# A change to a kernel

A Trainium2 kernel in raw Bass. Each change is traced through the code before it is run; then its result is given, and at the end why.

## The inputs

The reference program's inputs, by name, type and shape:

~~~text
x: float32 [32, 128, 128]
ctx_1024: float32 [32, 77, 128]
L0_xattn_Wq: float32 [128, 128]
L0_xattn_bq: float32 [128]
L0_xattn_Wk: float32 [128, 128]
L0_xattn_bk: float32 [128]
L0_xattn_Wv: float32 [128, 128]
L0_xattn_bv: float32 [128]
L0_xattn_Wo: float32 [128, 128]
L0_xattn_bo: float32 [128]
L0_ffn_Wg: float32 [8, 128]
L0_ffn_W1: float32 [8, 256, 128]
L0_ffn_b1: float32 [8, 256]
L0_ffn_W2: float32 [8, 256, 128]
L0_ffn_b2: float32 [8, 256]
L0_ffn_W3: float32 [8, 128, 256]
L0_ffn_b3: float32 [8, 128]
L1_xattn_Wq: float32 [128, 128]
L1_xattn_bq: float32 [128]
L1_xattn_Wk: float32 [128, 128]
L1_xattn_bk: float32 [128]
L1_xattn_Wv: float32 [128, 128]
L1_xattn_bv: float32 [128]
L1_xattn_Wp: float32 [128, 128]
L1_xattn_bp: float32 [128]
L1_ffn_rW: float32 [128, 8]
L1_ffn_rb: float32 [8]
L1_ffn_W1: float32 [8, 128, 512]
L1_ffn_b1: float32 [8, 512]
L1_ffn_W2: float32 [8, 512, 128]
L1_ffn_b2: float32 [8, 128]
L1_ffn_sW1: float32 [2, 128, 512]
L1_ffn_sb1: float32 [2, 512]
L1_ffn_sW2: float32 [2, 512, 128]
L1_ffn_sb2: float32 [2, 128]
~~~

## The kernel

This version passes the check below. Parts that the changes do not touch are left out, as marked.

~~~python
import numpy as np
import concourse.bass as bass
from concourse import mybir
from contextlib import ExitStack
F32 = mybir.dt.float32
F32R = mybir.dt.float32r
BF16 = mybir.dt.bfloat16
F16 = mybir.dt.float16
I32 = mybir.dt.int32
ALU = mybir.AluOpType
ACT = mybir.ActivationFunctionType
AX = mybir.AxisListType
P = 128
# ... lines 14 to 16 left out
DH = P // H
HG = 4
# ... lines 19 to 23 left out
BLK = 256
# ... lines 25 to 46 left out
GT = 4
# ... lines 48 to 104 left out
NSTILL = max(b for b, (kind, _) in enumerate(ORDER) if kind == "s") + 1
# ... lines 106 to 132 left out
def spread_constants():
    c = np.zeros((P, D_N), np.float32)
    k, f = np.arange(P), np.arange(P)
    for t in range(GT):
# ... lines 137 to 139 left out
                if h // HG == b // 3:
                    at = (t * 6 + b) * 32 + t * HG + h % HG
                    c[r, [at, at + 16]] = 1.0
        src = 32 * (f // 32) + HG * t + f % 32 // DH
        c[:, D_X + t * P:D_X + (t + 1) * P] = k[:, None] == src[None, :]
    return c
def after(eng, sem, count):
    if isinstance(count, int) and count <= 0:
        return
    eng.wait_ge(sem, count)
def live(n):
    return 0 <= n < NGRP
W_K0 = 4
W_Q0 = W_K0 + P
W_HEAD = W_Q0 + P
W_V0 = W_HEAD
W_O0 = W_V0 + P
W_R0 = W_O0 + P
W_Q1 = W_R0 + E
W_K1 = W_Q1 + P
W_V1 = W_K1 + P
W_P1 = W_V1 + P
W_R1 = W_P1 + P
W_N = W_R1 + E
def build(nc, a, out):
    ctx = ExitStack()
    with ctx:
        sems = {}
        def S(name):
            if name not in sems:
                sems[name] = ctx.enter_context(nc.semaphore(name))
            return sems[name]
        def sb(name, shape, dt=F32):
            return ctx.enter_context(nc.sbuf_tensor(name, shape, dt))
        x_sb = sb("x_sb", [P, NT, P])
        xa = sb("xa", [P, NT, TOPK, ROW])
        ids = sb("ids", [P, NPAIR], I32)
        w_all = sb("w_all", [P, NWB * WMAX])
        w_blk = [w_all[:, i * WMAX:(i + 1) * WMAX] for i in range(NWB)]
        w_sh = sb("w_sh", [P, WSC])
        sb2 = sb("sb2", [P, 1])
        cst = sb("cst", [P, K_N])
        wa = sb("wa", [P, W_N])
        wq0, wk0, wv0, wo0 = (wa[:, i:i + P] for i in (W_Q0, W_K0, W_V0, W_O0))
        wq1, wk1, wv1, wp1 = (wa[:, i:i + P] for i in (W_Q1, W_K1, W_V1, W_P1))
        wr = [wa[:, i:i + E] for i in (W_R0, W_R1)]
        qk_col = wa[:, 0:4]
        bias = sb("bias", [P, 6, P])
        rb = sb("rb", [P, E])
        tri = sb("tri", [P, P], BF16)
        pairm = sb("pairm", [P, P], BF16)
        same = sb("same", [P, P], BF16)
# ... lines 192 to 197 stand in the diff
        sm = [sb(f"sm{i}", [P, NCK * P]) for i in range(2)]
        kf4 = sb("kf4", [P, GT * NK])
        rden = sb("rden", [P, P])
        rdx = sb("rdx", [P, GT * P])
        cxm = sb("cxm", [P, 3, GT * H])
        lent = [sb(f"lent{i}", [P, 1024])[:] for i in range(2)]
        lg = sb("lg", [P, NT, E])
        lg2 = sb("lg2", [P, CT, E])
        eqs = sb("eqs", [P, CT, E])
        top = sb("top", [P, TOPK, CT])
        first = sb("first", [P, TOPK, CT])
        high_ = [sb(f"high{i}", [P, CT], I32) for i in range(2)]
        oh = sb("oh", [P, NT, TOPK, E], BF16)
        delta = [sb(f"delta{i}", [P, CT]) for i in range(2)]
        exd = [sb(f"exd{i}", [P, CT]) for i in range(2)]
        wsum = sb("wsum", [P, CT])
        gate = [xa[:, :, c, P + 1:P + 2].rearrange("p t o -> p (t o)") for c in range(TOPK)]
        csum = sb("csum", [P, NCH, P], BF16)
        cnt = sb("cnt", [1, E])
        cnt_i = sb("cnt_i", [1, E], I32)
        til_i = sb("til_i", [1, 2, E], I32)
        til = sb("til", [1, 2, E])
        upto = sb("upto", [1, 2, E, E])
        cum = sb("cum", [1, 2, E])
        excess = sb("excess", [1, 1])
        split = sb("split", [1, E])
        edge = sb("edge", [1, 2, E + 1])
        whole = sb("whole", [1, E])
        base = sb("base", [1, 2, E])
        tail_i = sb("tail_i", [1, E], I32)
        tail = sb("tail", [1, E])
        posn = sb("posn", [P, TOPK * CT, E])
        slot = sb("slot", [P, TOPK * CT])
        slot_i = sb("slot_i", [P, NPAIR], I32)
        inside = sb("inside", [1, 2, NSLOT, E])
        index = sb("index", [1, 2, NSLOT])
        spare = sb("spare", [1, 2, NSLOT])
        e_i = sb("e_i", [1, 3, 2 * NSLOT], I32)
        erow = sb("erow", [1, 3, 2 * NSLOT])
        mark = sb("mark", [1, 1])
        low_i = sb("low_i", [1, len(SETS) * NYB], I32)
        low = sb("low", [1, len(SETS) * NYB])
        pre = sb("pre", [1, len(SETS)])
        until = sb("until", [1, len(SETS)])
        below = sb("below", [1, len(SETS), NYB * NQ])
        xr = [sb(f"xr{i}", [P, 2, ROW]) for i in range(NXR)]
        xT = [sb(f"xT{i}", [P, BLK]) for i in range(2)]
        hg = [sb(f"hg{i}", [P, NC0, BLK]) for i in range(2)]
        hT = [sb(f"hT{i}", [P, NC1, BLK]) for i in range(2)]
        ysb = [sb(f"ysb{i}", [P, 2, P]) for i in range(NYB)]
        xeT_all = sb("xeT_all", [P, NT * P])
        hS = [sb(f"hS{i}", [P, GT * P]) for i in range(4)]
# ... lines 250 to 257 left out
        xn0, xnT0, oT0, xeT0 = lent[0][:, 0:512], lent[0][:, 512:1024], lent[1][:, 0:512], lent[1][:, 512:1024]
# ... lines 259 to 270 left out
        table = sb("table", [1, 1])
        pairs = [ctx.enter_context(nc.psum_tensor(f"pair{i}", [P, 1024], F32)) for i in range(4)]
        bank = [p[:, i * 512:(i + 1) * 512] for p in pairs for i in range(2)]
# ... lines 274 to 302 left out
        def _(sp):
# ... lines 304 to 400 left out
        def _(pool):
# ... lines 402 to 404 left out
            g.memset(ones_row[:], 1.0).then_inc(S("pool_const"), 1)
# ... lines 406 to 413 left out
            def link(ins):
                links[0] += 1
                ins.then_inc(S("pool_link"), 1)
                pool.wait_ge(S("pool_link"), links[0])
            def inverse_std(l, w, name, u):
                pool.wait_ge(S(f"{name}_var"), NGRP * l + u + 1)
                if name == "ln" and l == 0:
                    after(pool, S("xn_ready0"), u)
# ... lines 422 to 442 left out
            def attention0():
                def residual_bias(u):
                    pool.wait_ge(S("xn_ready0"), u + 1)
                    pool.wait_ge(S("bias0_ready"), 1)
                    xg = x_sb[:, GT * u:GT * (u + 1), :]
                    g.tensor_tensor(xg, xg, bias[:, 0, :].unsqueeze(1).to_broadcast([P, GT, P]), ALU.add)\
                        .then_inc(S("x_bias0"), 1)
                def keys(u):
                    pool.wait_ge(S("kf_ready"), u + 1)
                    after(pool, S("s_done"), 2 * GT * (u - 1))
                    for t in range(GT):
                        last = g.tensor_tensor(kblk[u % 2][t].rearrange("p (h k) -> p h k", h=HG),
                                               kf4[:, t * NK:(t + 1) * NK].unsqueeze(1).to_broadcast([P, HG, NK]),
                                               cst[:, K_H4:K_REV].unsqueeze(2).to_broadcast([P, HG, NK]), ALU.mult)
                    last.then_inc(S("kblk_ready"), 1)
                for v in range(-1, NGRP):
# ... lines 459 to 470 left out
                    if v == -1:
                        g.tensor_copy(kvm_all[:].rearrange("p (t c) -> p t c", t=NT)[:, :, P + H:KVC],
                                      cst[:, K_H16:K_H4].unsqueeze(1).to_broadcast([P, NT, H])).then_inc(S("kvm_const"), 1)
                    if live(v - 3):
                        scatter(0, v - 3, 4, 6)
                    if live(v - 2):
                        gate_exp(0, v - 2)
                    if live(v - 3):
                        scatter(0, v - 3, 6, NPS)
                    if live(v - 1):
                        inverse_std(0, 1, "lne", v - 1)
                residual_bias(U_LAST)
                scatter(0, U_LAST - 2, 0, 4)
                inverse_std(0, 1, "lne", U_LAST)
                gate_exp(0, U_LAST - 1)
                scatter(0, U_LAST - 2, 4, NPS)
                scatter(0, U_LAST - 1, 0, 2)
                gate_exp(0, U_LAST)
                scatter(0, U_LAST - 1, 2, NPS)
                scatter(0, U_LAST, 0, NPS)
            def attention1():
                for u in range(-2, NGRP + 2):
                    if live(u + 1):
                        inverse_std(1, 0, "ln", u + 1)
                    if live(u - 2):
                        scatter(1, u - 2, 3, NPS)
                    if live(u - 1):
                        gate_exp(1, u - 1)
                        scatter(1, u - 1, 0, 3)
                    if live(u):
                        inverse_std(1, 1, "lne", u)
            def results(l):
                for u in range(l * NB, (l + 1) * NB):
                    pool.wait_ge(S("y_ready"), u + 1)
                    for t in range(tiles_of(u)):
                        g.indirect_dma_start(y_dram[l], bass.IndirectOffsetOnAxis(
                            ap=xr[u % NXR][:, t, P:P + 1].bitcast(I32), axis=0), ysb[u % NYB][:, t, :], None)\
                            .then_inc(S(f"y_out{u % NYB}"), 16)
            def rows_sorted(l):
                pool.wait_ge(S("xs_padded"), 16 * (l + 1) * E)
                pool.wait_ge(S(f"rows{l}"), TOPK * 16 * NT)
                g.memset(mark[:], 0.0).then_inc(S("sorted"), 1)
            attention0()
            rows_sorted(0)
            results(0)
            attention1()
            rows_sorted(1)
            results(1)
        @block.scalar
        def _(act):
            s_ = nc.scalar
            def first_row(i, n):
                act.dma_start(bias[:, i, :], a[n].partition_broadcast(P)).then_inc(S("bias_in0"), 16)
            act.dma_start(wa[:, 0:W_HEAD], a["wa"][:, 0:W_HEAD]).then_inc(S("head_in"), 16)
            act.dma_start(cst[:], a["cst"]).then_inc(S("cst_in"), 16)
            act.dma_start(wa[:, W_HEAD:W_N], a["wa"][:, W_HEAD:W_N]).then_inc(S("wa_in"), 16)
# ... lines 527 to 533 stand in the diff
            def normed(w, t, dst, src):
                return s_.activation(dst, src, ACT.Identity, bias=nmr4[w][:, t:t + 1], scale=rstd4[w][:, t:t + 1])
            def keep_input(l, u):
                act.wait_ge(S("lne_norm"), NGRP * l + u + 1)
                for t in range(GT):
                    last = normed(1, t, xa[:, GT * u + t, :, 0:P],
                                  x_sb[:, GT * u + t, :].unsqueeze(1).to_broadcast([P, TOPK, P]))
                last.then_inc(S(f"xe_ready{l}"), 1)
            def norm_input(l, u, dst):
# ... lines 543 to 548 stand in the diff
                r = act.value_load(tail_i[0:1, k:k + 1], min_val=0, max_val=(E - 1) * PITCH + NTOK)
                act.dma_start(xs_dram[l][bass.ds(r, P), :], a["pads"][k * P:(k + 1) * P, :]).then_inc(S("xs_padded"), 16)
            def context_values(g):
                act.wait_ge(S("cx_vals"), g + 1)
                copy_out(kvm(g)[0:NK, :, 0:P], bank[2 + g % 2][0:NK, :].rearrange("k (t d) -> k t d", t=GT))\
                    .then_inc(S("cx_v"), 1)
            def context_exp(g):
                act.wait_ge(S("cx_sub"), g + 1)
                s_.activation(cxk[g][0:NK, :], cxk[g][0:NK, :], ACT.Exp).then_inc(S("cx_exp"), 1)
            def attention0():
                def exps(T, gs):
                    for gr in gs:
                        G = NG * T + gr
                        act.wait_ge(S("t_done"), G + 1)
                        after(act, S("pvd_done"), T - 1)
                        after(act, S("pvn_done"), T - 1)
                        n = unit_columns(gr)
                        s_.activation(pT[T % 2][gr][:, 0:n], bank[2 + gr % 2][:, 0:n], ACT.Exp, scale=SCALE)\
                            .then_inc(S("exp_done"), 1)
                def kept_turned(u):
                    act.wait_ge(S("xeT_done0"), u + 1)
                    copy_out(xeT0, bank[kept_bank(u)][:]).then_inc(S("xeT_ready0"), 1)
                def input_turned(u):
                    act.wait_ge(S("xnT_done0"), u + 1)
                    copy_out(xnT0, bank[7][:]).then_inc(S("xnT_ready0"), 1)
                def expanded(u):
                    act.wait_ge(S("rdx_done"), u + 1)
                    copy_out(rdx[:], bank[rdx_bank(u)][:]).then_inc(S("rdx_ready"), 1)
                def key_features(u):
                    act.wait_ge(S("k_done"), u + 1)
                    after(act, S("kblk_ready"), u)
                    s_.activation(kf4[:], bank[7][:, 0:GT * NK], ACT.Identity, bias=qk_col[:, 1:2])\
                        .then_inc(S("kf_ready"), 1)
                def values_kept(u):
                    act.wait_ge(S("v_done"), u + 1)
                    after(act, S("vm_ready"), vm_count(u - 1))
                    if u == 2:
                        act.wait_ge(S("vm_ready_a"), 16 * NVA)
                    copy_out(value_stage(u), bank[7 if u else 5][0:NK, :]).then_inc(S("v_kept"), 1)
                def queries(u):
                    act.wait_ge(S("q_done0"), u + 1)
                    after(act, S("s_done"), 2 * GT * (u - 1))
                    s_.activation(qT4[u % 2][:], bank[7][:], ACT.Identity, bias=qk_col[:, 0:1])\
                        .then_inc(S("qT_ready"), 1)
                def first_values():
                    act.wait_ge(S("v_kept"), 1)
                    blocks = w_all[:, 0:GT * VB].rearrange("p (x c) -> p x c", c=VB // 2)
                    stage = value_stage(0).rearrange("k (x c) -> k x c", c=P // 2)
                    for h, k0, k1, r0, col in value_pieces()[NVP - NVA:]:
                        act.dma_start(blocks[r0:r0 + k1 - k0, :, col:col + DH], stage[k0:k1, :, h * DH:(h + 1) * DH])\
                            .then_inc(S("vm_ready_a"), 16)
                for T in range(-GT, NT):
# ... lines 601 to 617 left out
                    if s == 1 and live(v + 1):
                        norm_input(0, v + 1, xn0)
# ... lines 620 to 639 left out
            def routed(l):
                nc_ = (NC0, NC1)[l]
                bcol = (B0, B1)[l]
                def up(u):
                    k, w, n = u % 2, w_blk[u % NWB], tiles_of(u) * P
                    for c in range(nc_):
                        src = chunk(bank[2 * k + c // 2], c % 2, BLK)[:, 0:n]
                        act.wait_ge(S("up_done"), 2 * u + c // 2 + 1)
                        if l == 0:
                            after(act, S("h_ready"), NC0 * (u - 2) + c + 1)
                            s_.activation(hg[k][:, c, 0:n], src, ACT.Silu, bias=w[:, bcol + c:bcol + c + 1])\
                                .then_inc(S("silu_done"), 1)
                        else:
                            after(act, S("down_done"), u - 1)
                            s_.activation(hT[k][:, c, 0:n], src, ACT.Gelu, bias=w[:, bcol + c:bcol + c + 1])\
# ... lines 655 to 659 left out
            def attention1():
                def gelu(u, k):
                    i = (16 * (u - 1) - 8 + k) // 2
                    if 0 <= i < NC1S * NGRP:
# ... lines 664 to 666 left out
                        s_.activation(hS[i % 4][:], bank[4 + i % 2][:], ACT.Gelu, bias=w_sh[:, col:col + 1])\
# ... lines 668 to 671 left out
                def shared_out(u):
# ... lines 673 to 676 left out
                    s_.activation(yS[u % 2][:], bank[6][:], ACT.Identity, bias=sb2[:], scale=1.0 / NSH)\
                        .then_inc(S("sy_ready"), 1)
                for u in range(-1, NGRP + 2):
# ... lines 680 to 687 left out
                    if live(u):
                        act.wait_ge(S("f_sub"), u + 1)
                        s_.activation(e4, qb4, ACT.Exp).then_inc(S("f_exp"), 1)
# ... lines 691 to 717 left out
        def _(dve):
            v = nc.vector
            links = [0]
            def link(ins):
                links[0] += 1
                ins.then_inc(S("route"), 1)
                dve.wait_ge(S("route"), links[0])
            def choose(l, c, k):
                ts = slice(c * CT, (c + 1) * CT)
                def over_e(ap):
                    return ap.unsqueeze(2).to_broadcast([P, CT, E])
                rev = cst[:, K_REV:K_LE].unsqueeze(1).to_broadcast([P, CT, E])
                if k == 0:
                    after(dve, S("delta"), NCH * l + c)
                    src = lg[:, ts, :]
                else:
                    src = lg2[:]
                    link(v.scalar_tensor_tensor(src, oh[:, ts, 0, :], -BIG, lg[:, ts, :], ALU.mult, ALU.add))
                link(v.reduce_max(top[:, k, :], src, AX.X))
                link(v.tensor_tensor(eqs[:], src, over_e(top[:, k, :]), ALU.is_equal))
# ... lines 738 to 745 left out
            def sums(l, c):
                n = NPS * E
                dve.wait_ge(S("colsum"), NCH * l + c + 1)
                v.tensor_copy(csum[0:n, c, :], rank_bank(l)[0:n, 0:1].to_broadcast([n, P])).then_inc(S("csum"), 1)
# ... lines 750 to 758 left out
            def slots(l, c):
# ... lines 760 to 766 left out
                link(v.tensor_tensor(posn[:, 0:n, :], rank_bank(l)[:, 0:n * E].rearrange("p (c e) -> p c e", e=E),
                                     cst[:, K_BASE:K_N].unsqueeze(1).to_broadcast([P, n, E]), ALU.add))
# ... lines 769 to 776 left out
            def block_list(l):
# ... lines 778 to 783 left out
                link(v.tensor_tensor(upto[:], til[:].unsqueeze(2).to_broadcast([1, 2, E, E]),
# ... lines 785 to 787 left out
                link(v.tensor_tensor(split[:], cum[:, 0, :], excess[:].to_broadcast([1, E]), ALU.min))
                link(v.tensor_tensor(edge[:, 0, 1:E + 1], cum[:, 0, :], split[:], ALU.subtract))
                link(v.tensor_tensor(edge[:, 1, 1:E + 1], cum[:, 1, :], split[:], ALU.add))
                def over_slots(ap):
                    return ap.unsqueeze(2).to_broadcast([1, 2, NSLOT, E])
                link(v.tensor_tensor(index[:], cst[0:1, K_INDEX:K_SPARE].rearrange("p (k i) -> p k i", k=2),
                                     edge[:, :, E:E + 1].to_broadcast([1, 2, NSLOT]), ALU.add))
                link(v.tensor_tensor(inside[:], over_slots(edge[:, :, 0:E]),
                                     index[:].unsqueeze(3).to_broadcast([1, 2, NSLOT, E]), ALU.is_le))
# ... lines 797 to 801 left out
                link(v.tensor_tensor(base[:], cst[0:1, K_BASE:K_N].unsqueeze(1).to_broadcast([1, 2, E]), edge[:, :, 0:E],
# ... lines 803 to 812 left out
            def low_counts(l):
                n = len(SETS)
                link(v.tensor_tensor(until[:], pre[:], edge[:, 0, E - 1:E].to_broadcast([1, n]), ALU.add))
                link(v.tensor_tensor(below[:, :, NSTILL:NB], index[:, 0, ISTILL:NBIG].unsqueeze(1)
                                     .to_broadcast([1, n, NB - NSTILL]),
                                     until[:].unsqueeze(2).to_broadcast([1, n, NB - NSTILL]), ALU.is_lt))
                link(v.reduce_sum(low[:].rearrange("p (i k) -> p i k", i=n),
                                  below[:].rearrange("p i (j k) -> p i k j", k=NYB), AX.X))
                done = cst[0:1, K_DONE + l * NYB:K_DONE + (l + 1) * NYB].unsqueeze(1).to_broadcast([1, n, NYB])
# ... lines 822 to 824 left out
            def routed(l):
# ... lines 826 to 841 left out
                def outputs(u):
# ... lines 843 to 846 left out
                    v.tensor_tensor(y, bank[4 + u % 2][:, 0:n * P].rearrange("p (t d) -> p t d", t=n),
                                    w_blk[u % NWB][:, ycol:ycol + P].unsqueeze(1).to_broadcast([P, n, P]), ALU.add)\
                        .then_inc(S("y_sum"), 1)
                    dve.wait_ge(S("y_sum"), u + 1)
                    v.tensor_tensor(y, y, xr[u % NXR][:, 0:n, P + 1:P + 2].to_broadcast([P, n, P]), ALU.mult)\
# ... lines 852 to 884 left out
            def context_shift(g):
# ... lines 886 to 889 left out
                v.tensor_tensor(heads(cxk[g][0:NK, :]), k, cxm[0:NK, 0, :].unsqueeze(2).to_broadcast([NK, GT * H, DH]),
                                ALU.subtract).then_inc(S("cx_sub"), 1)
            def context_soft(g, step):
# ... lines 893 to 899 left out
                if step == 2:
                    v.tensor_tensor(cx, cx, cxm[0:NK, 2, :].unsqueeze(2).to_broadcast([NK, GT * H, DH]), ALU.mult)\
                        .then_inc(S("cx_soft"), 1)
            def context_kept(g):
# ... lines 904 to 907 left out
                v.tensor_tensor(kv[:, :, :, 0:P], got[:, :, :, 0:P],
                                cst[:, K_BD:K_H16].unsqueeze(1).unsqueeze(1).to_broadcast([P, 2, 2, P]), ALU.mult)
                v.tensor_tensor(kv[:, :, :, P:P + H],
                                cst[:, K_H16:K_H4].unsqueeze(1).unsqueeze(1).to_broadcast([P, 2, 2, H]),
                                got[:, :, :, P:P + 1].to_broadcast([P, 2, 2, H]), ALU.mult).then_inc(S("kvm_ready"), 1)
            def attention0():
                def score(ab):
                    return pairs[0][:].rearrange("q (b c) -> q b c", b=2)[:, :, 0:HG * NK]\
                        .rearrange("q b (h k) -> q b h k", h=HG)
                def score_max(T, ab):
                    dve.wait_ge(S("s_done"), 2 * T + ab + 1)
                    link(v.reduce_max(smax[ab][:].rearrange("q (b h) -> q b h", b=2), score(ab), AX.X))
                def score_sub(T, ab):
                    after(dve, S("t_done"), NG * (T - 1) + 2 * ab + 2)
                    v.tensor_tensor(sm[ab][:, 0:SPAN].rearrange("q (b h k) -> q b h k", b=2, k=NK), score(ab),
                                    smax[ab][:].rearrange("q (b h) -> q b h", b=2).unsqueeze(3)
                                    .to_broadcast([P, 2, HG, NK]), ALU.subtract).then_inc(S("s_sub"), 1)
                def tiles(u):
                    return x_sb[:, GT * u:GT * (u + 1), :]
                def inverse_sums(u):
                    dve.wait_ge(S("pvd_done"), GT * (u + 1))
                    v.reciprocal(rden[:], bank[5][:, 0:P]).then_inc(S("rden"), 1)
                def logits(u):
                    dve.wait_ge(S("logit_done0"), u + 1)
                    v.tensor_copy(lg[:, GT * u:GT * (u + 1), :], bank[logit_bank(u)][:, 0:GT * E].rearrange("p (t e) -> p t e", e=E))\
                        .then_inc(S("lg_ready0"), 1)
                    dve.wait_ge(S("lg_ready0"), u + 1)
                def output(u):
                    dve.wait_ge(S("rdx_ready"), u + 1)
                    dve.wait_ge(S("pvn_done"), GT * (u + 1))
                    v.tensor_tensor(oT0, bank[4][:], rdx[:], ALU.mult).then_inc(S("o_ready0"), 1)
                def residual(u):
                    dve.wait_ge(S("proj_done0"), u + 1)
                    dve.wait_ge(S("x_bias0"), u + 1)
                    v.tensor_tensor(tiles(u), tiles(u), bank[proj_bank(u)][:].rearrange("p (t d) -> p t d", t=GT), ALU.add)\
                        .then_inc(S("x_added0"), 1)
                    dve.wait_ge(S("x_added0"), u + 1)
                def first_window(v_, s):
                    if s == 0 and live(v_ - 3):
                        gates(0, v_ - 3)
                    if s == 1 and live(v_ - 2):
                        logits(v_ - 2)
                    if s == 2 and live(v_ - 2):
                        choose(0, v_ - 2, 0)
                    if s == 3 and live(v_ - 1):
                        residual(v_ - 1)
                def second_window(v_, s):
                    if s == 0 and live(v_ - 3):
                        slots(0, v_ - 3)
                    if s == 0 and live(v_ - 1):
                        inverse_sums(v_ - 1)
                    if s == 1 and live(v_ - 1):
                        output(v_ - 1)
                    if s == 2 and live(v_ - 2):
                        choose(0, v_ - 2, 1)
                    if s == 3 and live(v_ - 2):
                        sums(0, v_ - 2)
                    if s == 3 and live(v_ - 1):
                        moments(0, 1, "lne", v_ - 1)
# ... lines 967 to 972 stand in the diff
                v.memset(ones_b[:], 1.0).then_inc(S("dve_const"), 1)
                link(v.memset(edge[:], 0.0))
                link(v.memset(pre[:], 0.0))
                link(v.memset(below[:], 0.0))
                v.tensor_copy(tri[:], cst[:, K_TRI:K_PAIR]).then_inc(S("dve_const"), 1)
                v.tensor_copy(pairm[:], cst[:, K_PAIR:K_SAME]).then_inc(S("dve_const"), 1)
                v.tensor_copy(same[:], cst[:, K_SAME:K_BD]).then_inc(S("dve_const"), 1)
                dve.wait_ge(S("head_in"), 16)
                v.tensor_copy(rden[:], qk_col[:, 2:3].to_broadcast([P, P])).then_inc(S("bv_wide"), 1)
                dve.wait_ge(S("kvm_const"), 1)
                for T in range(-GT, NT):
                    v_, s = divmod(T, GT)
                    if live(v_):
                        score_max(T, 0)
                        score_sub(T, 0)
                    first_window(v_, s)
                    if live(v_):
                        score_max(T, 1)
                        score_sub(T, 1)
                    second_window(v_, s)
                    if T == -2:
                        dve.wait_ge(S("bv_done"), 1)
                        dve.wait_ge(S("bias_in0"), 32)
                        v.tensor_tensor(bias[:, 0, :], bank[6][:, 0:P], bias[:, 1, :], ALU.add)\
                            .then_inc(S("bias0_ready"), 1)
                inverse_sums(U_LAST)
                gates(0, U_LAST - 2)
                slots(0, U_LAST - 2)
                output(U_LAST)
                v.tensor_copy(rden[:], qk_col[:, 3:4].to_broadcast([P, P])).then_inc(S("bv_wide"), 1)
                residual(U_LAST)
                moments(0, 1, "lne", U_LAST)
                logits(U_LAST - 1)
                choose(0, U_LAST - 1, 0)
                choose(0, U_LAST - 1, 1)
                sums(0, U_LAST - 1)
                context_shift(0)
                gates(0, U_LAST - 1)
                slots(0, U_LAST - 1)
                context_shift(1)
                logits(U_LAST)
                choose(0, U_LAST, 0)
                choose(0, U_LAST, 1)
                sums(0, U_LAST)
                context_shift(2)
                region_tails(0)
                block_list(0)
                context_shift(3)
                gates(0, U_LAST)
                slots(0, U_LAST)
                for g in range(4, NGRP):
# ... lines 1024 to 1034 left out
            def attention1():
                def over_d(ap):
                    return ap.unsqueeze(2).to_broadcast([P, GT * H, DH])
# ... lines 1038 to 1043 left out
                def with_bias(u):
                    dve.wait_ge(S("xn_ready1"), u + 1)
                    v.tensor_tensor(tiles(u), tiles(u), bias[:, 5, :].unsqueeze(1).to_broadcast([P, GT, P]), ALU.add)\
                        .then_inc(S("x_bias1"), 1)
                def query(u):
                    dve.wait_ge(S("q1_done"), u + 1)
                    link(v.tensor_tensor(qb4.rearrange("p (t d) -> p t d", t=GT),
                                         bank[1][:].rearrange("p (t d) -> p t d", t=GT),
                                         bias[:, 2, :].unsqueeze(1).to_broadcast([P, GT, P]), ALU.add))
                    link(v.reduce_max(fmax4[:], heads(qb4), AX.X))
                    v.tensor_tensor(heads(qb4), heads(qb4), over_d(fmax4[:]), ALU.subtract).then_inc(S("f_sub"), 1)
                def logits(u):
                    dve.wait_ge(S("logit_done1"), u + 1)
                    link(v.tensor_tensor(lg[:, GT * u:GT * (u + 1), :],
                                         bank[1][:, 0:GT * E].rearrange("p (t e) -> p t e", e=E),
                                         rb[:].unsqueeze(1).to_broadcast([P, GT, E]), ALU.add))
                def output(u):
                    def by_tile(ap):
                        return ap.rearrange("p (t h d) -> p t h d", t=GT, d=DH)
                    def over(a, b):
                        return frec4[:, :, a:b].unsqueeze(3).to_broadcast([P, GT, H, DH])
# ... lines 1065 to 1128 left out
        def _(pe):
            mm = nc.tensor.matmul
            def one(out_, l_, r_):
                return mm(out_, l_, r_, start=True, stop=True)
            def turn(out_, in_):
                return nc.tensor.transpose(out_, in_, ident)
            oh2 = oh[:].rearrange("p t c e -> p (t c e)")
            def column_sums(l, c):
                n = NPS * E
                pe.wait_ge(S("delta"), NCH * l + c + 1)
                after(pe, S("csum"), NCH * l + c - 1)
                one(rank_bank(l)[0:n, 0:1], oh2[:, c * n:(c + 1) * n], ones_b[:]).then_inc(S("colsum"), 1)
            def ranks(l, c):
                n = NPS * E
                pe.wait_ge(S("csum"), NCH * l + c + 1)
                after(pe, S("slots"), NCH * l + c - 1)
                o_ = rank_bank(l)[:, 0:n]
                mm(o_, tri[:], oh2[:, c * n:(c + 1) * n], start=True, stop=False)
                for k in range(c):
                    mm(o_, csum[0:n, k, :], same[0:n, 0:n], start=False, stop=False)
                mm(o_, csum[0:n, c, :], pairm[0:n, 0:n], start=False, stop=True).then_inc(S("ranks"), 1)
                if c == NCH - 1:
                    for k in range(NCH):
                        last = mm(bank[4 - l][:, 0:E], csum[0:n, k, :], same[0:n, 0:E], start=(k == 0),
                                  stop=(k == NCH - 1))
                    last.then_inc(S("counts"), 1)
            def context_values(g):
                after(pe, S("cx_v"), g - 1)
                for t in range(GT):
                    at = (GT * g + t) * NK
                    last = one(bank[2 + g % 2][0:NK, t * P:(t + 1) * P], ctx_all[:, at:at + NK], wv1)
                last.then_inc(S("cx_vals"), 1)
            def context_keys(g):
                after(pe, S("cx_sub"), g - 1)
                mm(bank[g % 2][0:NK, :], ones_row[:, 0:NK], bias[0:1, 3, :].unsqueeze(1).to_broadcast([1, GT, P]),
                   start=True, stop=False)
                for t in range(GT):
                    at = (GT * g + t) * NK
                    last = mm(bank[g % 2][0:NK, t * P:(t + 1) * P], ctx_all[:, at:at + NK], wk1,
                              start=False, stop=(t == GT - 1))
                last.then_inc(S("cx_keys"), 1)
            def keep_clock(n, b):
                for _ in range(n):
                    one(bank[b][:], ident, cst[:, 0:512])
            def context_product(g):
                pe.wait_ge(S("cx_soft"), g + 1)
                after(pe, S("kvm_ready"), g - 1)
                for t in range(GT):
                    at = t // 2 * 512 + t % 2 * (P + 1)
                    last = one(pairs[2 + g % 2][:, at:at + P + 1], cxk[g][0:NK, t * P:(t + 1) * P],
                               kvm(g)[0:NK, t, 0:P + 1])
                last.then_inc(S("kvp_done"), 1)
# ... lines 1181 to 1190 stand in the diff
                        pe.wait_ge(S("qT_ready"), u + 1)
                        pe.wait_ge(S("kblk_ready"), u + 1)
                    after(pe, S("s_sub"), 2 * T + ab)
                    for i in range(2):
                        r = slice(32 * (2 * ab + i), 32 * (2 * ab + i) + 32)
                        last = one(bank[i][:, 0:HG * NK], tile(qT4[u % 2], t)[r, :], kblk[u % 2][t][r, :])
                    last.then_inc(S("s_done"), 1)
                def turns(T, gs):
                    for gr in gs:
                        G = NG * T + gr
                        pe.wait_ge(S("s_sub"), 2 * T + gr // 2 + 1)
                        after(pe, S("exp_done"), G - 1)
                        for i in range(unit_columns(gr) // P):
                            last = turn(tile(bank[2 + gr % 2], i), tile(sm[gr // 2], 3 * (gr % 2) + i))
                        last.then_inc(S("t_done"), 1)
                def weights_of(T, gr, i):
                    c = chunk_of(3 * (gr % 2) + i)
                    return tile(pT[T % 2][gr // 2 * 2 + c // 3], c % 3)
                def weighted(T):
                    u, t = divmod(T, GT)
                    pe.wait_ge(S("exp_done"), NG * (T + 1))
                    if t == 0:
                        pe.wait_ge(S("vm_ready"), vm_count(u + 1))
                        if u == 0:
                            pe.wait_ge(S("vm_ready_a"), 16 * NVA)
                        after(pe, S("o_ready0"), u)
                    for i in range(3):
                        for gr in range(NG):
                            r = slice(32 * gr, 32 * gr + 32)
                            at = (gr * 3 + i) * 32
                            last = mm(tile(bank[4], t)[r, :], vm(u, t)[:, at:at + 32], weights_of(T, gr, i),
                                      start=(i == 0), stop=(i == 2))
                    last.then_inc(S("pvn_done"), 1)
                def summed(T):
                    u, t = divmod(T, GT)
                    if T == 0:
                        pe.wait_ge(S("dcst_in"), 16)
                    if t == 0:
                        after(pe, S("rden"), u)
                    pe.wait_ge(S("exp_done"), NG * (T + 1))
                    for i in range(3):
                        for gr in range(NG):
                            r = slice(32 * gr, 32 * gr + 32)
                            at = (t * 6 + gr % 2 * 3 + i) * 32
                            last = mm(bank[5][r, 0:P], dcst[:, at:at + 32], weights_of(T, gr, i),
                                      start=(t == 0 and i == 0), stop=(t == GT - 1 and i == 2))
                    last.then_inc(S("pvd_done"), 1)
                def logits(u):
                    pe.wait_ge(S("xeT_ready0"), u + 1)
                    for t in range(GT):
                        last = one(bank[logit_bank(u)][:, t * E:(t + 1) * E], tile(xeT0, t), wr[0])
                    last.then_inc(S("logit_done0"), 1)
                def expand(u):
                    pe.wait_ge(S("rden"), u + 1)
                    if u != U_LAST:
                        after(pe, S("lg_ready0"), u)
                    for t in range(GT):
                        last = one(tile(bank[rdx_bank(u)], t), dcst[:, D_X + t * P:D_X + (t + 1) * P], rden[:])
                    last.then_inc(S("rdx_done"), 1)
                def kept_turned(u):
                    pe.wait_ge(S("xe_ready0"), u + 1)
                    if u != U_LAST:
                        after(pe, S("slots"), u)
                    for t in range(GT):
                        last = turn(tile(bank[kept_bank(u)], t), xa[:, GT * u + t, 0, 0:P])
                    last.then_inc(S("xeT_done0"), 1)
                def keys(u):
                    after(pe, S("qT_ready"), u)
                    if u == 0:
                        pe.wait_ge(S("head_in"), 16)
                    pe.wait_ge(S(f"ctx_in{min(u, NEARLY)}"), 16)
                    one(bank[7][:, 0:GT * NK], wk0, ctx_all[:, u * GT * NK:(u + 1) * GT * NK])\
                        .then_inc(S("k_done"), 1)
                def values(u):
                    pe.wait_ge(S("kf_ready"), u + 1)
                    if u == 0:
                        pe.wait_ge(S("wa_in"), 16)
                    for t in range(GT):
                        at = (GT * u + t) * NK
# ... lines 1270 to 1281 stand in the diff
                def project(u):
                    pe.wait_ge(S("o_ready0"), u + 1)
# ... lines 1284 to 1297 stand in the diff
                        input_turned(v + 1)
                    if s == 3 and live(v - 2):
                        after(pe, S("x_added0"), v)
                        column_sums(0, v - 2)
                    if T > 0 and s > 1:
                        weighted(T - 1)
                    if T > 0 and s == 0:
                        summed(T - 1)
                    if 0 <= T + 1 < NT:
# ... lines 1307 to 1312 stand in the diff
                        summed(T - 1)
                    if s == 0 and live(v - 2):
                        kept_turned(v - 2)
                    if s == 0 and live(v + 1):
                        keys(v + 1)
                    if s == 1 and live(v + 1):
# ... lines 1319 to 1332 stand in the diff
                pe.wait_ge(S("s_sub"), 2 * NT)
                pe.wait_ge(S("bias_in0"), 32)
                context_keys(0)
                kept_turned(U_LAST - 1)
                project(U_LAST)
                logits(U_LAST - 1)
                context_keys(1)
                context_values(0)
                context_values(1)
                column_sums(0, U_LAST - 1)
                ranks(0, U_LAST - 1)
                kept_turned(U_LAST)
                context_values(2)
                logits(U_LAST)
                context_keys(2)
                context_values(3)
                pe.wait_ge(S("slots"), U_LAST)
                column_sums(0, U_LAST)
                ranks(0, U_LAST)
                pe.wait_ge(S("bv_wide"), 2)
                one(bank[5][:, 0:P], rden[:], wp1).then_inc(S("bv_done"), 1)
                for g in range(3, NGRP):
                    context_keys(g)
                    if live(g + 1):
                        context_values(g + 1)
            def routed(l):
                nc_ = (NC0, NC1)[l]
                nu = UP // P
                u0, u1 = l * NB, (l + 1) * NB
                def h_count(u):
                    return NC0 * NB * l + nc_ * (u - u0)
                def turn_x(u):
                    pe.wait_ge(S(f"xr_in{u % NXR}"), 16 * (u // NXR + 1))
                    after(pe, S("xT_ready"), u)
                    for t in range(tiles_of(u)):
                        last = turn(bank[6][:, t * P:(t + 1) * P], xr[u % NXR][:, t, 0:P])
                    last.then_inc(S("xT_done"), 1)
                def up(u):
                    k, w, n = u % 2, w_blk[u % NWB], tiles_of(u) * P
                    pe.wait_ge(S("xT_ready"), u + 1)
                    pe.wait_ge(S(f"w_in{u % NWB}"), 16 * (u // NWB + 1))
                    after(pe, S("h_ready"), h_count(max(u - 1, u0)))
                    for c in range(nu):
                        last = one(chunk(bank[2 * k + c // 2], c % 2, BLK)[:, 0:n], chunk(w, c, P), xT[k][:, 0:n])
                        if c % 2 == 1:
                            last.then_inc(S("up_done"), 1)
                def down(u):
                    k, w = u % 2, w_blk[u % NWB]
                    after(pe, S("y_sum"), u - 1)
                    pe.wait_ge(S("h_ready"), h_count(u + 1))
                    for t in range(tiles_of(u)):
                        for c in range(nc_):
# ... lines 1385 to 1406 left out
            def attention1():
                def tile(ap, t):
                    return ap[:, t * P:(t + 1) * P]
# ... lines 1410 to 1415 left out
                def shared_up(i):
# ... lines 1417 to 1420 left out
                    one(bank[4 + i % 2][:], w_sh[:, s * B1 + c * P:s * B1 + (c + 1) * P],
# ... lines 1422 to 1431 left out
                def shared_turn(u):
# ... lines 1433 to 1435 left out
                    for t in range(GT):
                        last = turn(tile(bank[7], t), tile(yS[u % 2], t))
                    last.then_inc(S("sT_done"), 1)
                def turns(src, name):
                    for t in range(GT):
                        last = turn(tile(bank[0], t), src(t))
# ... lines 1442 to 1446 left out
                def query(u):
                    pe.wait_ge(S("xnT_ready1"), u + 1)
                    after(pe, S("x_added1"), u)
                    for t in range(GT):
                        last = one(tile(bank[1], t), tile(xnT4, t), wq1)
# ... lines 1452 to 1459 left out
                def logits(u):
                    pe.wait_ge(S("xeT_ready1"), u + 1)
                    for t in range(GT):
                        last = one(bank[1][:, t * E:(t + 1) * E], tile(xeT_all, GT * u + t), wr[1])
                    last.then_inc(S("logit_done1"), 1)
                def values(u):
# ... lines 1466 to 1468 left out
                    for t in range(GT):
                        last = one(nums[:, t, 0:KVC], tile(eT4, t), kvm_all[:, (GT * u + t) * KVC:(GT * u + t + 1) * KVC])
# ... lines 1471 to 1474 left out
                def project(u):
                    pe.wait_ge(S("oT_ready1"), u + 1)
                    for t in range(GT):
                        last = one(tile(bank[1], t), tile(oT4, t), wp1)
# ... lines 1479 to 1564 left out
~~~

## The check

Each version is built for the chip and then run in the instruction-level simulator with its race detector on. The run must end, and the outputs must be finite and agree with the reference within bounds. A version can fail by a data race, a semaphore race, a deadlock, NaN or inf, wrong values, a read of memory that it has not written, or a refusal by the build. The simulator fills memory that was never written with NaN and refuses most reads of bytes that still belong to an earlier tile.

## Change 1, to the kernel above

~~~diff
--- before.py
+++ after.py
@@ -192,6 +192,7 @@
         ones_b = sb("ones_b", [P, 1], BF16)
         ones_row = sb("ones_row", [1, P])
         ident = cst[:, K_ID:K_TRI]
+        warm = sb("warm", [P, P])
         kvm_all = sb("kvm_all", [P, NT * KVC])
         wide = [sb(f"wide{g}", [P, 512]) for g in range(NG)]
         smax = [sb(f"smax{i}", [P, 2 * HG]) for i in range(2)]
@@ -527,7 +528,7 @@
             first_row(1, "bo0")
             first_row(3, "bk1")
             act.wait_ge(S("pool_const"), 8)
-            s_.activation(table[:], ones_row[:, 0:1], ACT.Exp).then_inc(S("table"), 1)
+            s_.activation(table[:], ones_row[:, 0:1], ACT.Exp)
             act.wait_ge(S("head_in"), 16)
             def copy_out(dst, src):
                 return s_.activation(dst, src, ACT.Copy)
@@ -543,6 +544,8 @@
                 act.wait_ge(S("ln_norm"), NGRP * l + u + 1)
                 for t in range(GT):
                     last = normed(0, t, dst[:, t * P:(t + 1) * P], x_sb[:, GT * u + t, :])
+                    if l == 0 and u == 0 and t < GT - 1:
+                        last.then_inc(S("xn_tile"), 1)
                 last.then_inc(S(f"xn_ready{l}"), 1)
             def tail_rows(l, k):
                 act.wait_ge(S("tails"), l + 1)
@@ -967,6 +970,7 @@
                     if s == (3 if v_ < 0 else 1) and live(v_ + 2):
                         dve.wait_ge(S(f"x_in{min(v_ + 2, NEARLY)}"), 16)
                         moments(0, 0, "ln", v_ + 2)
+                link(v.memset(warm[:], 0.0))
                 dve.wait_ge(S("x_in0"), 16)
                 moments(0, 0, "ln", 0)
                 dve.wait_ge(S("cst_in"), 16)
@@ -1181,10 +1185,9 @@
             def attention0():
                 def tile(ap, t):
                     return ap[:, t * P:(t + 1) * P]
-                def turns4(b, src, name):
-                    for t in range(GT):
-                        last = turn(tile(bank[b], t), tile(src, t))
-                    last.then_inc(S(name), 1)
+                def busy(n, reps):
+                    for _ in range(n):
+                        one(bank[3][:, 0:reps * P], warm[:], warm[:].unsqueeze(1).to_broadcast([P, reps, P]))
                 def score(T, ab):
                     u, t = divmod(T, GT)
                     if t == 0 and ab == 0:
@@ -1270,12 +1273,17 @@
                         last = one(tile(bank[7 if u else 5], t)[0:NK, :], ctx_all[:, at:at + NK], wv0)
                     last.then_inc(S("v_done"), 1)
                 def input_turned(u):
-                    pe.wait_ge(S("xn_ready0"), u + 1)
                     if u == 0:
                         pe.wait_ge(S("cst_in"), 16)
                     else:
                         pe.wait_ge(S("v_kept"), u + 1)
-                    turns4(7, xn0, "xnT_done0")
+                    for t in range(GT):
+                        if u == 0 and t < GT - 1:
+                            pe.wait_ge(S("xn_tile"), t + 1)
+                        else:
+                            pe.wait_ge(S("xn_ready0"), u + 1)
+                        last = turn(tile(bank[7], t), tile(xn0, t))
+                    last.then_inc(S("xnT_done0"), 1)
                 def query(u):
                     pe.wait_ge(S("xnT_ready0"), u + 1)
                     one(bank[7][:], wq0, xnT0).then_inc(S("q_done0"), 1)
@@ -1284,14 +1292,20 @@
                     for t in range(GT):
                         last = one(tile(bank[proj_bank(u)], t), tile(oT0, t), wo0)
                     last.then_inc(S("proj_done0"), 1)
+                pe.wait_ge(S("route"), 1)
+                busy(3, 4)
                 for T in range(-GT, NT):
                     v, s = divmod(T, GT)
+                    if T == -3:
+                        busy(1, 2)
                     if live(v):
                         score(T, 1)
                     if s == 1 and live(v - 2):
                         logits(v - 2)
                     if live(v):
                         turns(T, (0, 1))
+                    if T in (0, 1):
+                        busy(1, 4)
                     if s == 1 and live(v - 1):
                         expand(v - 1)
                     if s == 2 and live(v + 1):
@@ -1307,6 +1321,8 @@
                         score(T + 1, 0)
                     if live(v):
                         turns(T, (2, 3))
+                    if T in (0, 1):
+                        busy(1, 4)
                     if T > 0 and s <= 1:
                         weighted(T - 1)
                     if T > 0 and s > 0:
@@ -1319,14 +1335,19 @@
                         values(v + 1)
                     if s == 2 and live(v - 1):
                         project(v - 1)
+                    if T == -2:
+                        busy(1, 2)
                     if s == 2 and live(v + 1):
                         query(v + 1)
+                    if T == -2:
+                        busy(1, 2)
                     if s == 3 and live(v - 2):
                         ranks(0, v - 2)
                     if T == -3:
                         pe.wait_ge(S("bv_wide"), 1)
                         one(bank[6][:, 0:P], rden[:], wo0).then_inc(S("bv_done"), 1)
                         pe.wait_ge(S("dve_const"), 4)
+                        busy(1, 2)
                 summed(NT - 1)
                 weighted(NT - 1)
                 expand(U_LAST)
~~~

### Trace

1. Hunks in order.
 - A: `warm = sb("warm", [P, P])`, a new fp32 SBUF buffer of 512 bytes per partition.
 - B: the ScalarE table preload into `table` loses `.then_inc(S("table"), 1)`.
 - C: `norm_input` adds `S("xn_tile")` increments for l = 0, u = 0, t = 0..2.
 - D: VectorE `link(v.memset(warm[:], 0.0))` goes before `moments(0, 0, "ln", 0)`; it increments `S("route")`.
 - E: `turns4` is removed; `busy(n, reps)` is added, writing `bank[3][:, 0:reps * P]` from `warm`.
 - F: `input_turned` has its turn loop inlined, with waits on `xn_tile` or `xn_ready0` per tile; output is bank 7.
 - G: `pe.wait_ge(S("route"), 1)`, `busy(3, 4)`, `busy(1, 2)` at T = -3, and `busy(1, 4)` after `turns(T, (0, 1))` for T = 0, 1.
 - H: `busy(1, 4)` after `turns(T, (2, 3))` for T = 0, 1.
 - I: `busy(1, 2)` twice at T = -2, around `query`, and once more at the end of T = -3.

2. Hunk A. The growth is 512 bytes per partition, and the total cannot be formed because the size constants are left out. `warm` is written only by the memset of hunk D and read only by `busy`.

3. Hunk B. Does anything wait on `S("table")`? No printed line does. ScalarE lines are left out, so a later wait cannot be excluded by reading. The activation reads `ones_row[:, 0:1]` after `act.wait_ge(S("pool_const"), 8)`, which is unchanged. No printed line reads `table`. Nothing in the printed code turns this into a fault.

4. Hunk C. For u = 0 the loop issues four activations. Those for t = 0, 1, 2 carry `xn_tile` and raise it to 1, 2, 3; t = 3 is `last` at the end of the loop and carries `xn_ready0`. No instruction carries two increments. ScalarE's queue is strict FIFO according to the Trainium skill (PSUM page), so the order of the three increments is fixed. For u = 1 the condition is false and the old behaviour stays. For l = 1 it is false too.

5. Hunk F. `input_turned(0)` runs at v = -1, s = 2, that is T = -2. It waits `cst_in` at 16, so `ident` is present. Tile 0 waits `xn_tile` 1, tile 1 waits 2, tile 2 waits 3, tile 3 waits `xn_ready0` 1. Each wait is met by the activation that wrote that same slice of `xn0`. For u = 1 every tile waits `xn_ready0` at 2, after `v_kept` at 2, which guards bank 7. The removed first wait on `xn_ready0` is thus replaced tile by tile. `last.then_inc(S("xnT_done0"), 1)` still counts once per u. ScalarE reaches `norm_input(0, 0, xn0)` at T = -3 without needing `xnT_done0`, so no cycle arises here. `turns4` has no other use in the printed lines.

6. Hunk D and the wait on `route`. `link` gives `then_inc(S("route"), 1)` followed by a VectorE wait on the running count, so increments come one at a time. Could the PE wait for 1 be met by another increment than the memset's? In the printed part of `attention0` the memset is the first link executed; the earlier lines are definitions. Only VectorE increments `route` in the printed lines. The wait closes on the memset, and `warm` is written before PE reads it.

7. Operand legality of `busy`. The stationary operand is `warm[:]`, 128 columns of fp32. The moving operand is `warm` broadcast to [128, 4, 128], that is 512 columns, and the output is 512 fp32, exactly one 2 KiB bank. This fits the limit of one bank per matmul. `one` sets start and stop, so each run overwrites its output with zeros. The question that remains is who else uses bank 3.

8. Bank 3 before T = 0. `busy(3, 4)` and the runs at T = -3 and T = -2 write bank 3. In printed lines the other work of those trips uses bank 7 (`keys`, `input_turned`, `query`), bank 5 (`values(0)`) and bank 6 (`bv_done`). Scores use banks 0 and 1 and start at `score(0, 0)`, in trip T = -1. `turns` first touches banks 2 and 3 at T = 0. PE MATMULs complete in program order, so these early writes precede that turn. These calls close.

9. Bank 3 at T = 0, hunk G. The order on PE is `score(0, 1)`, then `turns(0, (0, 1))`, then `busy(1, 4)`.
 - In `turns`, gr = 0 writes `bank[2 + gr % 2]` = bank 2 and gr = 1 writes bank 3; the last turn of each increments `t_done`, giving 1 and 2.
 - ScalarE's `exps` for gr = 1 has G = 1: it waits `act.wait_ge(S("t_done"), G + 1)` = 2, then runs `s_.activation(pT[T % 2][gr][:, 0:n], bank[2 + gr % 2][:, 0:n], ACT.Exp, scale=SCALE)`, reading bank 3, columns 0 to n.
 - `busy(1, 4)` then writes `bank[3][:, 0:512]`, which contains every column that the activation reads.

10. Is there a wait between the turn of gr = 1 and `busy`? The guard inside `turns` is `after(pe, S("exp_done"), G - 1)`. For G = 0 the count is -1, and for G = 1 it is 0; `after` returns at once for both. `busy` contains no wait. Between `turns(T, (0, 1))` and `if T in (0, 1): busy(1, 4)` there is nothing else. So at this point PE has waited on no `exp_done` at all, while ScalarE may start its read as soon as `t_done` is 2. The write of bank 3 and the read of bank 3 have no order.

11. Could ScalarE be ordered ahead some other way? PE's next wait on this bank is in `turns(0, (2, 3))`: for gr = 3, G = 3, the guard is `exp_done` at 2, which is the read of G = 1. That wait stands after `busy`, not before it. Nothing makes this ScalarE read wait for `busy` either, since it waits only for `t_done` at 2, and that increment stands on the turn before `busy`. Neither direction is ordered.

12. Could the accesses be harmless, for instance different quadrants? `bank[3][:, 0:reps * P]` spans all 128 partitions, and so does the activation's `bank[2 + gr % 2][:, 0:n]`. The Trainium skill (PSUM page) states that two engines on one bank and quadrant at once raise a collision, and a TensorE write against a ScalarE read is among the measured pairs. The bytes overlap as well, so this is also a plain write against read.

13. Hunk H repeats the pattern. After `turns(0, (2, 3))`, gr = 3 has just filled bank 3 and raised `t_done` to 4; `exps` of G = 3 waits for 4 and reads bank 3, while `busy(1, 4)` writes it with only `exp_done` at 2 behind it. At T = 1, after gr = 1, G = 5 and the guard gives `exp_done` at 4, which is the earlier G = 3; the read of G = 5 is again unordered against `busy`.

14. What would the values be? If `busy` lands before the activation, scores become 0 and the exponentials 1, which gives finite but wrong weights. So wrong values are a possible second consequence, depending on timing. Since neither wait chain covers the pair, the race itself is present on every schedule, and the detector meets it at T = 0, long before outputs are compared.

15. Weighing. The per-tile handoff of `xn0`, the `warm` write and the early `busy` calls close on printed lines. The removed `table` increment is open only through unseen lines. The unordered PE write of bank 3 against ScalarE's exponential read of that bank is certain and is met first. The forecast is a data race on PSUM bank 3.

Verdict before the run: it fails with a data race (chance of passing: 4 in 100).

### Result

The version failed with a data race.

~~~text
PsumBankConflict: PSUM bank conflict (core 0): Activation READ(pair1) and the earlier PE WRITE(pair1) both use PSUM bank 3, partitions 0-31, and nothing orders them: the earlier instruction is PE instruction #28 and engine Activation is only synchronized with PE instructions through #27.
Prior Instruction I-9519 :  PE Matmult out=[dt.float32@pair1_set+512:[[1024, 128], [1, 512]]] in=[dt.float32@warm_set:[[128, 128], [0, 4], [1, 128]], dt.float32@warm_set:[[128, 128], [1, 128]]] start_tensor_calc=True stop_tensor_calc=True tile_size=(128, 128) tile_position=(0, 0) 
Current Instruction I-4585 : ACT Activation wait:S[t_done]>=2 out=[dt.float32@wide1_set:[[512, 128], [1, 256]]] in=[dt.float32@pair1_set+512:[[1024, 128], [1, 256]], 0, 0.3535533845424652, 0] func=ActivationFunctionType.Exp  update:S[exp_done]++1
~~~

## Trying a fix

Steps 9 and 10 found this: the prior PE Matmult writes 512 columns of `pair1` from `warm`; Activation, waiting only for `t_done` 2, reads 256 there, synchronized through PE #27, not #28. `busy` needs a bank unread until T = 1: bank 4, first used by `weighted(0)`, covers every call.

~~~diff
--- before.py
+++ after.py
@@ -1188,5 +1188,5 @@
                 def busy(n, reps):
                     for _ in range(n):
-                        one(bank[3][:, 0:reps * P], warm[:], warm[:].unsqueeze(1).to_broadcast([P, reps, P]))
+                        one(bank[4][:, 0:reps * P], warm[:], warm[:].unsqueeze(1).to_broadcast([P, reps, P]))
                 def score(T, ab):
                     u, t = divmod(T, GT)
~~~

The last `busy` precedes `weighted(0)` in PE's order at T = 1. That product starts with `start=(i == 0)`, so the zeros cannot enter its sums, and VectorE reads bank 4 only after `pvn_done` reaches 4. No count or buffer changes. The remaining risk is a left-out early use of bank 4, or a second fault in the `xn_tile` handoff; both look small, so passing is likely. Chance of passing: 90 in 100.

The patched version passed the check.

The run confirms that the overlap on bank 3 is gone and that nothing else fails the check; the patched version was not run on a chip. The patch cures the fault: no wait is added, and every `busy` call keeps its count and width. It moves all the calls in one line, the ones of hunk H and the early ones too. No run tested the other hunks alone.

## Why change 1 failed

The PSUM page of the Trainium skill gives the rule: two engines on one bank and quadrant need an ordering. Before the change, `after(pe, S("exp_done"), G - 1)` stood ahead of the next write by `turns` to bank 2 or bank 3; `busy` writes without that guard.

The fault is one that a chip could meet: that page measures such an overlap as a collision, and `busy` landing first would overwrite scores with zeros (not run).

The trace in hindsight. Steps 9 to 11 decided it, and they hold. The result supports the per-tile `xn_tile` waits of steps 4 and 5 and the removal of the `table` increment in step 3, which rested on left-out lines: the patched version keeps both and passes. The patch moves the early bank 3 writes of step 8 to bank 4 as well; step 8 closes them by PE order. The second place, in step 13, is moved by the same line; its failure was not run separately.

To carry over. When matmuls are added between a producer and the next PE work, check whether another engine may still be using the same bank and quadrants with nothing to order the two: the consumer's semaphore count covers only PE work up to its increment, and the later guard protects only what stands after it.
